# Hot-table lookups extended to the last batch block, with the lookup buffering, fetch layout and stage schedule reworked to match

A Trainium2 kernel in raw Bass, reviewed for correctness before it was run.

## The reference

~~~python
import numpy as np
import jax
import jax.numpy as jnp
def _softmax(x, axis=-1):
    return jax.nn.softmax(x, axis=axis)
def _gelu(x):
    return jax.nn.gelu(x, approximate=True)
def _silu(x):
    return jax.nn.silu(x)
def _sigmoid(x):
    return jax.nn.sigmoid(x)
def _layernorm(x, axis=-1, eps=1e-05):
    m = jnp.mean(x, axis=axis, keepdims=True)
    v = jnp.var(x, axis=axis, keepdims=True)
    return (x - m) / jnp.sqrt(v + eps)
def _scatter_add(tgt, idx, src, axis=0):
    return tgt.at[idx].add(src)
def _segment_sum(src, seg, n):
    return jax.ops.segment_sum(src, seg, n)
kernel_name = 'mk_dlrm_tower_d1_rec_r8_2fca9b'
def setup_inputs(seed: int=0):
    np.random.seed(seed)
    _w = jnp.asarray
    def _rec_inputs():
        import jax
        import jax.numpy as jnp
        _tk = jax.random.key(seed)
        dense_ctx = jax.random.normal(jax.random.fold_in(_tk, 190), (512, 16), jnp.float32)
        ids = jnp.stack([jax.random.randint(jax.random.fold_in(_tk, 200 + f), (512,), 0, v, jnp.int32) for f, v in enumerate([12500, 1000, 1000, 1250, 12500, 12500, 12500, 1000, 12500, 1000, 1250, 1250, 1000, 1250, 1000, 1000, 12500, 1250, 12500, 1250, 12500, 1250, 1250, 1000, 1000, 1250, 1250, 1250, 1250, 1250, 1000, 1000])], axis=1)
        tbl_0 = 0.05 * jax.random.normal(jax.random.fold_in(_tk, 500 + 0), (12500, 256), jnp.float32)
        tbl_1 = 0.05 * jax.random.normal(jax.random.fold_in(_tk, 500 + 1), (1000, 256), jnp.float32)
        tbl_2 = 0.05 * jax.random.normal(jax.random.fold_in(_tk, 500 + 2), (1000, 256), jnp.float32)
        tbl_3 = 0.05 * jax.random.normal(jax.random.fold_in(_tk, 500 + 3), (1250, 256), jnp.float32)
        tbl_4 = 0.05 * jax.random.normal(jax.random.fold_in(_tk, 500 + 4), (12500, 256), jnp.float32)
        tbl_5 = 0.05 * jax.random.normal(jax.random.fold_in(_tk, 500 + 5), (12500, 256), jnp.float32)
        tbl_6 = 0.05 * jax.random.normal(jax.random.fold_in(_tk, 500 + 6), (12500, 256), jnp.float32)
        tbl_7 = 0.05 * jax.random.normal(jax.random.fold_in(_tk, 500 + 7), (1000, 256), jnp.float32)
        tbl_8 = 0.05 * jax.random.normal(jax.random.fold_in(_tk, 500 + 8), (12500, 256), jnp.float32)
        tbl_9 = 0.05 * jax.random.normal(jax.random.fold_in(_tk, 500 + 9), (1000, 256), jnp.float32)
        tbl_10 = 0.05 * jax.random.normal(jax.random.fold_in(_tk, 500 + 10), (1250, 256), jnp.float32)
        tbl_11 = 0.05 * jax.random.normal(jax.random.fold_in(_tk, 500 + 11), (1250, 256), jnp.float32)
        tbl_12 = 0.05 * jax.random.normal(jax.random.fold_in(_tk, 500 + 12), (1000, 256), jnp.float32)
        tbl_13 = 0.05 * jax.random.normal(jax.random.fold_in(_tk, 500 + 13), (1250, 256), jnp.float32)
        tbl_14 = 0.05 * jax.random.normal(jax.random.fold_in(_tk, 500 + 14), (1000, 256), jnp.float32)
        tbl_15 = 0.05 * jax.random.normal(jax.random.fold_in(_tk, 500 + 15), (1000, 256), jnp.float32)
        tbl_16 = 0.05 * jax.random.normal(jax.random.fold_in(_tk, 500 + 16), (12500, 256), jnp.float32)
        tbl_17 = 0.05 * jax.random.normal(jax.random.fold_in(_tk, 500 + 17), (1250, 256), jnp.float32)
        tbl_18 = 0.05 * jax.random.normal(jax.random.fold_in(_tk, 500 + 18), (12500, 256), jnp.float32)
        tbl_19 = 0.05 * jax.random.normal(jax.random.fold_in(_tk, 500 + 19), (1250, 256), jnp.float32)
        tbl_20 = 0.05 * jax.random.normal(jax.random.fold_in(_tk, 500 + 20), (12500, 256), jnp.float32)
        tbl_21 = 0.05 * jax.random.normal(jax.random.fold_in(_tk, 500 + 21), (1250, 256), jnp.float32)
        tbl_22 = 0.05 * jax.random.normal(jax.random.fold_in(_tk, 500 + 22), (1250, 256), jnp.float32)
        tbl_23 = 0.05 * jax.random.normal(jax.random.fold_in(_tk, 500 + 23), (1000, 256), jnp.float32)
        tbl_24 = 0.05 * jax.random.normal(jax.random.fold_in(_tk, 500 + 24), (1000, 256), jnp.float32)
        tbl_25 = 0.05 * jax.random.normal(jax.random.fold_in(_tk, 500 + 25), (1250, 256), jnp.float32)
        tbl_26 = 0.05 * jax.random.normal(jax.random.fold_in(_tk, 500 + 26), (1250, 256), jnp.float32)
        tbl_27 = 0.05 * jax.random.normal(jax.random.fold_in(_tk, 500 + 27), (1250, 256), jnp.float32)
        tbl_28 = 0.05 * jax.random.normal(jax.random.fold_in(_tk, 500 + 28), (1250, 256), jnp.float32)
        tbl_29 = 0.05 * jax.random.normal(jax.random.fold_in(_tk, 500 + 29), (1250, 256), jnp.float32)
        tbl_30 = 0.05 * jax.random.normal(jax.random.fold_in(_tk, 500 + 30), (1000, 256), jnp.float32)
        tbl_31 = 0.05 * jax.random.normal(jax.random.fold_in(_tk, 500 + 31), (1000, 256), jnp.float32)
        _rk = jax.random.fold_in(_tk, 7)
        W_top1 = 0.0441942 * jax.random.normal(jax.random.fold_in(_tk, 801), (512, 512), jnp.float32)
        W_top2 = 0.0441942 * jax.random.normal(jax.random.fold_in(_tk, 802), (512, 256), jnp.float32)
        W_top3 = 0.0625 * jax.random.normal(jax.random.fold_in(_tk, 803), (256, 1), jnp.float32)
        b_top1 = jnp.zeros((512,), jnp.float32)
        b_top2 = jnp.zeros((256,), jnp.float32)
        return (dense_ctx, ids, tbl_0, tbl_1, tbl_2, tbl_3, tbl_4, tbl_5, tbl_6, tbl_7, tbl_8, tbl_9, tbl_10, tbl_11, tbl_12, tbl_13, tbl_14, tbl_15, tbl_16, tbl_17, tbl_18, tbl_19, tbl_20, tbl_21, tbl_22, tbl_23, tbl_24, tbl_25, tbl_26, tbl_27, tbl_28, tbl_29, tbl_30, tbl_31, W_top1, b_top1, W_top2, b_top2, W_top3)
    dense_ctx, ids, tbl_0, tbl_1, tbl_2, tbl_3, tbl_4, tbl_5, tbl_6, tbl_7, tbl_8, tbl_9, tbl_10, tbl_11, tbl_12, tbl_13, tbl_14, tbl_15, tbl_16, tbl_17, tbl_18, tbl_19, tbl_20, tbl_21, tbl_22, tbl_23, tbl_24, tbl_25, tbl_26, tbl_27, tbl_28, tbl_29, tbl_30, tbl_31, W_top1, b_top1, W_top2, b_top2, W_top3 = _rec_inputs()
    def _L0_rec_setup():
        import jax, jax.numpy as jnp
        import numpy as np
        B, N, D = (1024, 32, 256)
        key = jax.random.key(seed)
        x = jax.random.normal(key, (B, N, D), dtype=jnp.float32)
        return {'x': x}
    _L0_rec_all = _L0_rec_setup()
    _L0_rec_in = {k: v for k, v in _L0_rec_all.items() if k in ()}
    del _L0_rec_all
    return {'dense_ctx': dense_ctx, 'ids': ids, 'tbl_0': tbl_0, 'tbl_1': tbl_1, 'tbl_2': tbl_2, 'tbl_3': tbl_3, 'tbl_4': tbl_4, 'tbl_5': tbl_5, 'tbl_6': tbl_6, 'tbl_7': tbl_7, 'tbl_8': tbl_8, 'tbl_9': tbl_9, 'tbl_10': tbl_10, 'tbl_11': tbl_11, 'tbl_12': tbl_12, 'tbl_13': tbl_13, 'tbl_14': tbl_14, 'tbl_15': tbl_15, 'tbl_16': tbl_16, 'tbl_17': tbl_17, 'tbl_18': tbl_18, 'tbl_19': tbl_19, 'tbl_20': tbl_20, 'tbl_21': tbl_21, 'tbl_22': tbl_22, 'tbl_23': tbl_23, 'tbl_24': tbl_24, 'tbl_25': tbl_25, 'tbl_26': tbl_26, 'tbl_27': tbl_27, 'tbl_28': tbl_28, 'tbl_29': tbl_29, 'tbl_30': tbl_30, 'tbl_31': tbl_31, 'W_top1': W_top1, 'b_top1': b_top1, 'W_top2': W_top2, 'b_top2': b_top2, 'W_top3': W_top3}
def reference(dense_ctx, ids, tbl_0, tbl_1, tbl_2, tbl_3, tbl_4, tbl_5, tbl_6, tbl_7, tbl_8, tbl_9, tbl_10, tbl_11, tbl_12, tbl_13, tbl_14, tbl_15, tbl_16, tbl_17, tbl_18, tbl_19, tbl_20, tbl_21, tbl_22, tbl_23, tbl_24, tbl_25, tbl_26, tbl_27, tbl_28, tbl_29, tbl_30, tbl_31, W_top1, b_top1, W_top2, b_top2, W_top3):
    import jax
    import jax.numpy as jnp
    def _L0_rec_ref(x):
        import jax, jax.numpy as jnp
        import numpy as np
        B, N, D = (1024, 32, 256)
        b, n, d = x.shape
        iu, ju = jnp.triu_indices(n, k=1)
        dots = jnp.einsum('bnd,bmd->bnm', x, x)
        return dots[:, iu, ju]
    e = jnp.stack([tbl_0[ids[:, 0]], tbl_1[ids[:, 1]], tbl_2[ids[:, 2]], tbl_3[ids[:, 3]], tbl_4[ids[:, 4]], tbl_5[ids[:, 5]], tbl_6[ids[:, 6]], tbl_7[ids[:, 7]], tbl_8[ids[:, 8]], tbl_9[ids[:, 9]], tbl_10[ids[:, 10]], tbl_11[ids[:, 11]], tbl_12[ids[:, 12]], tbl_13[ids[:, 13]], tbl_14[ids[:, 14]], tbl_15[ids[:, 15]], tbl_16[ids[:, 16]], tbl_17[ids[:, 17]], tbl_18[ids[:, 18]], tbl_19[ids[:, 19]], tbl_20[ids[:, 20]], tbl_21[ids[:, 21]], tbl_22[ids[:, 22]], tbl_23[ids[:, 23]], tbl_24[ids[:, 24]], tbl_25[ids[:, 25]], tbl_26[ids[:, 26]], tbl_27[ids[:, 27]], tbl_28[ids[:, 28]], tbl_29[ids[:, 29]], tbl_30[ids[:, 30]], tbl_31[ids[:, 31]]], axis=1)
    z = _L0_rec_ref(e)
    z = z.reshape(z.shape[0], -1)
    h = jnp.concatenate([z, dense_ctx], axis=1)
    h = jnp.maximum(h @ W_top1 + b_top1, 0.0)
    h = jnp.maximum(h @ W_top2 + b_top2, 0.0)
    y = h @ W_top3
    return y
_drawn_inputs = setup_inputs
def setup_inputs(seed=0):
    import zlib
    import numpy as np
    out = dict(_drawn_inputs(seed))
    spreads = {'b_top1': (0.0, 0.1), 'b_top2': (0.0, 0.1)}
    factors = {}
    for name, (base, spread) in spreads.items():
        noise = np.random.default_rng([zlib.crc32(name.encode()), seed]).standard_normal(out[name].shape)
        drawn = base * np.exp(spread * noise) if base else spread * noise
        out[name] = jnp.asarray(drawn.astype(out[name].dtype))
    for name, factor in factors.items():
        out[name] = (out[name] * factor).astype(out[name].dtype)
    return out
~~~

## The kernel before

This version passed the check below.

Parts that the change does not touch are left out, as marked.

~~~python
from contextlib import ExitStack
import concourse.bass as bass
from concourse import mybir
F32 = mybir.dt.float32
I32 = mybir.dt.int32
U8 = mybir.dt.uint8
ALU = mybir.AluOpType
ACT = mybir.ActivationFunctionType
P = 128
FIELDS = 32
QUADS = P // FIELDS
BATCH = 512
DIM = 256
CHUNKS = DIM // P
GROUPS = BATCH // QUADS
SLOTS = FIELDS // QUADS
H1 = 512
H2 = 256
N1 = H1 // P
N2 = H2 // P
DENSE = 16
ROW_BYTES = DIM * 4
BLOCK = 128
BLOCKS = BATCH // BLOCK
BLOCK_GROUPS = BLOCK // QUADS
HOTS = (0, 4, 4, 0)
HOT = max(HOTS)
HOT_CHUNKS = 8
HOT_BATCH = BATCH - BLOCK
UNIT = tuple((l, b) for b in range(BLOCKS - 1) for l in range(HOT - HOTS[b + 1], HOT))
UNITS = len(UNIT)
UNIT_STEPS = HOT_CHUNKS * CHUNKS
MASKS = 3
COLD = tuple(FIELDS - hot for hot in HOTS)
OWN = tuple(QUADS * cold for cold in COLD)
BLOCK_FETCHES = tuple(BLOCK_GROUPS - hot for hot in HOTS)
FIRST_FETCH = tuple(sum(BLOCK_FETCHES[:b]) for b in range(BLOCKS))
FETCHES = sum(BLOCK_FETCHES)
PAIRS = FETCHES // 2
RING = 10
PARTS = tuple((BLOCK_GROUPS * b + first, BLOCK_GROUPS * b + end) for b in range(BLOCKS)
              for first, end in (((0, 16), (16, 32)) if b < BLOCKS - 2 else
                                 ((0, 16), (16, 24), (24, 32)) if b < BLOCKS - 1 else
                                 ((0, 8), (8, 16), (16, 24), (24, 32))))
SET = 32
SETS = BLOCK // SET
FIRST_SET = len(PARTS) - SETS
HALF = FIELDS // 2
FOURS = HALF // QUADS
PACKED = FOURS + 1
ALONE = ((3, 15, 0), (2, 11, 60))
MOVED = ((1, 7, 20, 0), (0, 3, 24, 1))
DENSE_ALONE = 104
MOVES = len(ALONE) + len(MOVED)
XT_SLOTS = 4
SINGLE = (43, 83, 109)
SP_ROWS = 320
ACT_ROWS = P * len(SINGLE) - SP_ROWS
ACT_ROW_PAIRS = range(10, 42)
LOAD = 32
GATHERED = tuple(n for n in range(FETCHES) if n not in SINGLE)
FIRST_IDLE_PASSES = (26, 36)
WIDE = H2 // QUADS
TAIL = H2 + WIDE
FIRST_PAIR = tuple(first // 2 for first in FIRST_FETCH)
SETS_AT = {PAIRS - n: what for n, what in ((7, ("h1", 0)), (6, ("turn", 0)), (5, ("h2", 0)),
# ... lines 67 to 79 left out
def dots_by_pair():
    at = {}
    for part, (_, end) in enumerate(PARTS[:-1]):
        ready = next(pair for pair in range(PAIRS) if groups_by(pair) >= end)
        if part >= FIRST_SET:
            first, pieces = ready + 1, ((0, 4), (4, 8))
        elif end == BLOCK_GROUPS * (BLOCKS - 1):
            first, pieces = ready + 2, ((0, 8),)
        elif end == BLOCK_GROUPS * (BLOCKS - 1) - 8:
            first, pieces = ready + 2, ((0, 4), (4, 8))
        else:
            first, pieces = ready + 2, ((0, 2), (2, 4), (4, 6), (6, 8))
        for i, piece in enumerate(pieces):
            at.setdefault(first + i, []).append((part, piece))
    return at
DOTS_AT = dots_by_pair()
MOVE_AT = {**{FIRST_PAIR[1] + 4 + n: ((0, n),) for n in range(MOVES)},
           **{FIRST_PAIR[2] + 4 + n: ((1, n),) for n in range(MOVES)},
           FIRST_PAIR[3] + 1: ((2, 0), (2, 1)), FIRST_PAIR[3] + 2: ((2, 2), (2, 3))}
def mlp_stages():
    at = {}
    for n in range(2 * N1):
        at.setdefault(26 + n, []).append(("h1", 0, n // 2, n % 2, 2))
    for m in range(N2):
        at.setdefault(35 + m, []).append(("h2", 0, m))
    at.setdefault(38, []).append(("y", 0))
    for m in range(N1):
        at.setdefault(FIRST_PAIR[2] + 9 + m, []).append(("h1", 1, m, 0, 1))
    for m in range(N2):
        at.setdefault(FIRST_PAIR[2] + 14, []).append(("h2", 1, m))
    at.setdefault(FIRST_PAIR[2] + 15, []).append(("y", 1))
    for m in range(N1):
        at.setdefault(FIRST_PAIR[3] + 5 + m, []).append(("h1", 2, m, 0, 1))
    for m in range(N2):
        at.setdefault(FIRST_PAIR[3] + 10, []).append(("h2", 2, m))
    at.setdefault(FIRST_PAIR[3] + 11, []).append(("y", 2))
    return at
MLP_AT = mlp_stages()
def lookups_by_pair():
    at = {}
    pair = 1
    for unit in range(UNITS):
        first = 0
        for steps in (4, 4, 4, 4) if unit % 4 in (1, 2) else (5, 5, 6):
            at[pair] = (unit, first, first + steps)
            first += steps
            pair += 1
    return at
LOOKUP_AT = lookups_by_pair()
UNIT_END = {unit: pair for pair, (unit, _, end) in LOOKUP_AT.items() if end == UNIT_STEPS}
FIRST_USE = {l: min(n for n, (table, _) in enumerate(UNIT) if table == l) for l, _ in UNIT}
UNIT_START = {unit: pair for pair, (unit, first, _) in LOOKUP_AT.items() if first == 0}
TAIL_AT = 17
LOAD_AT = {TAIL_AT: ("tail",), 1: ("table", 1, 0), 2: ("table", 1, 1), 4: ("table", 2, 0), 5: ("table", 2, 1), 7: ("table", 3, 0), 8: ("table", 3, 1), 6: ("ids", 1),
           **{10 + n: ("w1_packed", n) for n in range(PACKED)}, 16: ("w2",),
           **{24 + n: ("w1", n) for n in range(SLOTS)}}
def tower_kernel(nc, ids, single_ids, hot_ids, hot_tables, tables, dense, w1, w1_packed, w2, vectors, tail, y):
    with ExitStack() as ctx:
        def sb(name, shape, dt=F32):
            return ctx.enter_context(nc.sbuf_tensor(name, shape, dt))
        def psum(name, shape):
            return ctx.enter_context(nc.psum_tensor(name, shape, F32))
        def sem(name):
            return ctx.enter_context(nc.semaphore(name))
        ids_sb = sb("ids_sb", [P, 2, FETCHES], I32)
        idx = sb("idx", [P, FETCHES], I32)
        ident = sb("ident", [P, P])
        rows = sb("rows", [P, RING, DIM])
        single_sb = sb("single_sb", [1, 2, SP_ROWS + ACT_ROWS], I32)
        row_at = sb("row_at", [1, SP_ROWS + ACT_ROWS], I32)
        single_rows = sb("single_rows", [P, len(SINGLE), DIM])
        hot_ids_sb = sb("hot_ids_sb", [P, BLOCKS - 1, HOT, BLOCK], I32)
        hot_number_i = sb("hot_number_i", [P, HOT_CHUNKS], I32)
        hot_number = sb("hot_number", [P, HOT_CHUNKS])
        hot_sb = sb("hot_sb", [P, HOT, HOT_CHUNKS, DIM])
        mask = sb("mask", [P, MASKS, HOT_CHUNKS, BLOCK])
        hot_xt = sb("hot_xt", [P, CHUNKS, HOT_BATCH, HOT])
        xt = sb("xt", [P, XT_SLOTS, CHUNKS, 2, QUADS, FIELDS])
        last_xt = sb("last_xt", [P, BLOCKS - 1, CHUNKS, HOT, QUADS, FIELDS])
        z = sb("z", [P, SLOTS, BATCH])
# ... lines 160 to 171 left out
        adder = sb("adder", [P, SET])
        h2 = sb("h2", [P, N2, BLOCK])
        y_row = sb("y_row", [1, BATCH])
        single_u8 = single_rows[:].bitcast(U8)
        tables_u8 = tables.rearrange("r d -> (r d)").bitcast(U8)
        b1 = vec_sb[:, 0:N1]
        b2 = vec_sb[:, N1:N1 + N2]
        w3 = vec_sb[:, N1 + N2:N1 + 2 * N2]
        b2_row = tail_sb[:, 0:H2]
        w3_wide = tail_sb[:, H2:TAIL]
        xt_ps = psum("xt_ps", [P, 2, CHUNKS, 2, P])
        gram_ps = psum("gram_ps", [P, 3, 16, FIELDS])
        hot_ps = psum("hot_ps", [P, 4, BLOCK])
        act_ps = psum("act_ps", [P, 4, BLOCK])
        dve_ps = psum("dve_ps", [P, 4, BLOCK])
        h1_ps = [act_ps[:, 0, :], dve_ps[:, 0, :], act_ps[:, 1, :], dve_ps[:, 1, :]]
        h2_ps = [act_ps[:, 2, :], dve_ps[:, 2, :]]
        y_ps = dve_ps[0:1, 3, :]
        last_ps = [xt_ps[:, PAIRS % 2, 0, 0, :], hot_ps[:, 0, :]]
        last_banks = [gram_ps[:, n].rearrange("p a b -> p (a b)")[:, 0:P]
                      for n in ((len(PARTS) - 2) % 3, (len(PARTS) - 3) % 3)]
        set_sum_ps = [hot_ps[:, 2, :]] * (SETS - 1) + [last_banks[0]]
        set_turned_ps = [hot_ps[:, 3, :]] * (SETS - 1) + [last_banks[1]]
        set_h2_ps = [act_ps[:, 3, 0:WIDE]] * (SETS - 1) + [dve_ps[:, 0, 0:WIDE]]
        set_y_ps = [xt_ps[0:1, n // (SETS - 1), 0, 0, SET * n:SET * (n + 1)] for n in range(SETS)]
        ids_loaded = sem("ids_loaded")
        single_loaded = sem("single_loaded")
        hot_ids_loaded = [sem(f"hot_ids_loaded_{n}") for n in range(BLOCKS - 1)]
        hot_loaded = [[sem(f"hot_loaded_{l}_{n}") for n in range(2)] for l in range(HOT)]
        dense_loaded = sem("dense_loaded")
        w1_loaded = sem("w1_loaded")
        w1_packed_loaded = sem("w1_packed_loaded")
        z_zeroed = sem("z_zeroed")
        dense_alone_loaded = sem("dense_alone_loaded")
        moved = [sem(f"moved_{b}") for b in range(BLOCKS - 1)]
        w2_loaded = sem("w2_loaded")
        vec_loaded = sem("vec_loaded")
        idx_ready = sem("idx_ready")
# ... lines 210 to 249 left out
        z_by_quad = z[:].rearrange("p s (g q) -> p q g s", q=QUADS)
        def copy_dots(copy, quads, part, piece):
            first, end = PARTS[part]
            for q, jq in [(q, jq) for q in quads for jq in range(QUADS)][piece[0]:piece[1]]:
# ... lines 254 to 264 left out
            return last
        def copy_own(copy, pair, places):
            bank, slot = pair % 2, pair % XT_SLOTS
            if not HOTS[block_of(2 * pair)]:
# ... lines 269 to 271 left out
            return copy(xt[:, slot, :, places].rearrange("p k l q f -> p (k l) q f")[:, :, :, 0:COLD[b]],
                        xt_ps[:, bank, :, places, 0:OWN[b]].rearrange("p k l (q f) -> p (k l) q f", q=QUADS))
        def copy_shared(copy, fetch, ps, chunks, count):
            b = block_of(fetch)
            field = fetch - FIRST_FETCH[b]
            to = last_xt[:, b - 1, chunks, 0:HOTS[b]].rearrange("p k g q f -> p k (g q) f")
            return copy(to[:, :, :, field:field + count].rearrange("p k s f -> p k f s"), ps)
        def place_hot(copy, pair):
            s = QUADS * group_of(2 * pair) - BLOCK
            b = block_of(2 * pair)
            return copy(xt[:, pair % XT_SLOTS].rearrange("p k l q f -> p k (l q) f")[:, :, :, COLD[b]:FIELDS],
                        hot_xt[:, :, s:s + 2 * QUADS, HOT - HOTS[b]:HOT])
        def place_hot_last(copy, b):
            s = BLOCK * b - QUADS * HOTS[b]
            return copy(last_xt[:, b - 1, :, 0:HOTS[b]].rearrange("p k g q f -> p k (g q) f")[:, :, :, COLD[b]:FIELDS],
                        hot_xt[:, :, s:s + QUADS * HOTS[b], HOT - HOTS[b]:HOT])
        def fetch_rows(engine, kind, lo, hi):
# ... lines 289 to 291 left out
            for n, start in enumerate(starts):
                at, p = divmod(lo + n, P)
                yield engine.dma_start(single_u8[p:p + 1, at, :], tables_u8[bass.ds(start, ROW_BYTES)]
                                       ).then_inc(single_landed[at], 16)
        block = ctx.enter_context(nc.Block())
        @block.sync
        def _(sp):
            sp.dma_start(ids_sb[:], ids).then_inc(ids_loaded, 16)
            sp.dma_start(single_sb[:], single_ids).then_inc(single_loaded, 16)
            sp.wait_ge(row_at_ready, 1)
            for lo in range(0, SP_ROWS, LOAD):
                for _ in fetch_rows(sp, mybir.EngineType.SP, lo, min(lo + LOAD, SP_ROWS)):
                    pass
            sp.wait_ge(y_copied, BLOCKS + 1)
            sp.dma_start(y.rearrange("b o -> o b"), y_row[:]).then_inc(y_stored, 16)
            sp.wait_ge(y_stored, 16)
# ... lines 308 to 325 left out
        def _(pe):
# ... lines 327 to 334 left out
            def transpose_fetch(fetch):
                x = fetched(fetch)
                for k in range(CHUNKS):
                    last = nc.tensor.transpose(xt_ps[:, fetch // 2 % 2, k, fetch % 2, :], x[:, P * k:P * (k + 1)],
                                               ident[:])
                last.then_inc(transposed, 1)
            def gram_group(g, group_xt):
                part = max(n for n in range(len(PARTS)) if g >= PARTS[n][0])
# ... lines 343 to 346 left out
                for k in range(CHUNKS):
                    for q in range(QUADS):
                        x = group_xt[:, k, q, :]
                        last = nc.tensor.matmul(gram_ps[FIELDS * q:FIELDS * (q + 1), part % 3, at, :],
                                                x, x, start=(k == 0), stop=(k == CHUNKS - 1))
                last.then_inc(gram_done, 1)
            def gram_fetch(fetch):
                gram_group(group_of(fetch), xt[:, fetch // 2 % XT_SLOTS, :, fetch % 2])
            def gram_last(b):
                pe.wait_ge(hot_placed_last, sum(hot > 0 for hot in HOTS[:b + 1]))
                for n in range(HOTS[b]):
                    gram_group(BLOCK_GROUPS * (b + 1) - HOTS[b] + n, last_xt[:, b - 1, :, n])
            def wait_placed(pair):
                if HOTS[block_of(2 * pair)]:
                    pe.wait_ge(hot_placed, placed_by(pair))
            def gram_pair(pair):
                pe.wait_ge(xt_ready, pair + 1)
                wait_placed(pair)
                for place in range(2):
                    gram_fetch(2 * pair + place)
                b = block_of(2 * pair)
                if HOTS[b] and pair == last_pair(b):
                    gram_last(b)
            def look_up(unit, first, end):
                l, b = UNIT[unit]
                for step in range(first, end):
                    k, c = divmod(step, HOT_CHUNKS)
                    if step == 0:
                        pe.wait_ge(mask_ready, unit + 1)
                        if unit:
                            pe.wait_ge(hot_copied, unit)
                    if unit == FIRST_USE[l] and k == 0 and c % (HOT_CHUNKS // 2) == 0:
                        pe.wait_ge(hot_loaded[l][2 * c // HOT_CHUNKS], 16)
                    last = nc.tensor.matmul(hot_ps[:, k, :], hot_sb[:, l, c, P * k:P * (k + 1)],
                                            mask[:, unit % MASKS, c, :],
                                            start=(c == 0), stop=(c == HOT_CHUNKS - 1))
                if end == UNIT_STEPS:
                    last.then_inc(looked_up, 1)
            def idle(passes):
                for _ in range(passes):
                    nc.tensor.transpose(hot_ps[:, 0, :], ident[:], ident[:])
            def h1_part(b, m, n, count):
                if n == 0:
                    if m == 0 and b:
                        pe.wait_ge(h2_act, b)
                    elif m == 1 and b:
                        pe.wait_ge(y_copied, b)
                    elif m >= 2:
                        pe.wait_ge(h1_dve if m % 2 else h1_act, 2 * b + 1)
                if n == 0 and m == 0:
                    parts = sum(end <= BLOCK_GROUPS * (b + 1) for _, end in PARTS)
                    pe.wait_ge(z_dve, parts)
# ... lines 399 to 409 left out
                if n == count - 1:
                    last.then_inc(h1_done, 1)
            def set_h1_sums(n):
                if n == 0:
                    pe.wait_ge(dense_loaded, 16)
                    pe.wait_ge(w1_loaded, 16 * SLOTS)
                    pe.wait_ge(hot_copied, UNITS)
                elif n < SETS - 1:
                    pe.wait_ge(set_h1_act, n)
# ... lines 419 to 421 left out
                for s in range(SLOTS):
                    for m in range(N1):
                        last = nc.tensor.matmul(set_sum_ps[n][SET * m:SET * (m + 1), :], z[:, s, first:first + SET],
                                                w1_sb[:, s, P * m:P * (m + 1)],
                                                start=(s == 0), stop=(s == SLOTS - 1))
                last.then_inc(set_summed, 1)
            def set_turn(n):
                if n == SETS - 1:
                    pe.wait_ge(last_copied_dve, 1)
                else:
                    pe.wait_ge(set_copied, n + 1)
                nc.tensor.transpose(set_turned_ps[n], set_sums[:, n, :], ident[:]).then_inc(set_turned, 1)
            def set_h2(n):
                if n == 0:
                    pe.wait_ge(tail_loaded, 16)
                    pe.wait_ge(adder_ready, 1)
                    pe.wait_ge(h2_act, BLOCKS - 1)
                elif n == SETS - 1:
                    pe.wait_ge(y_copied, BLOCKS - 1)
                else:
                    pe.wait_ge(set_parts_dve, n)
# ... lines 443 to 449 left out
                for k in range(N1):
                    for t in range(QUADS):
                        last = nc.tensor.matmul(set_h2_ps[n][SET * t:SET * (t + 1), :], set_h1[:, n, k, :],
                                                w2_sb[:, k, WIDE * t:WIDE * (t + 1)],
                                                start=False, stop=(k == N1 - 1))
                last.then_inc(set_h2_done, 1)
            def set_y(n):
                pe.wait_ge(set_parts_dve, n + 1)
                nc.tensor.matmul(set_y_ps[n], set_parts[:, n:n + 1], adder[:]).then_inc(set_y_done, 1)
            def set_at(pair):
                if pair in SETS_AT:
# ... lines 461 to 467 left out
            def h2_part(b, m):
# ... lines 469 to 471 left out
                for k in (0, 2, 1, 3):
                    if m == 0 and k % 2:
                        pe.wait_ge(h1_dve, 2 * b + k // 2 + 1)
                    last = nc.tensor.matmul(h2_ps[m], w2_sb[:, k, P * m:P * (m + 1)],
                                            h1[:, k, :], start=(k == 0), stop=(k == N1 - 1))
                last.then_inc(h2_done, 1)
            def y_all(b):
                if b == 0:
                    pe.wait_ge(vec_loaded, 16)
                pe.wait_ge(h2_dve, b + 1)
                for m in reversed(range(N2)):
                    if m == 0:
                        pe.wait_ge(h2_act, b + 1)
                    last = nc.tensor.matmul(y_ps, w3[:, m:m + 1], h2[:, m, :],
                                            start=(m == N2 - 1), stop=(m == 0))
                last.then_inc(y_done, 1)
            def mlp_at(pair):
                for kind, *what in MLP_AT.get(pair, ()):
                    if kind == "h1":
                        h1_part(*what)
                    elif kind == "h2":
                        h2_part(*what)
                    else:
                        y_all(*what)
            pe.wait_ge(ident_ready, 1)
            idle(FIRST_IDLE_PASSES[0])
            for place in range(2):
                transpose_fetch(place)
            idle(FIRST_IDLE_PASSES[1])
            for pair in range(1, PAIRS - 1):
                if pair >= 2:
                    pe.wait_ge(xt_ready, pair - 1)
                for place in range(2):
                    transpose_fetch(2 * pair + place)
                if pair % 2 == 0:
                    gram_pair(pair - 2)
                    gram_pair(pair - 1)
                if pair in LOOKUP_AT:
                    look_up(*LOOKUP_AT[pair])
                mlp_at(pair)
                set_at(pair)
            gram_pair(PAIRS - 2)
            transpose_fetch(FETCHES - 2)
            x = fetched(FETCHES - 1)
            pe.wait_ge(set_h1_act, 2)
            for k in range(CHUNKS):
                last = nc.tensor.transpose(last_ps[k], x[:, P * k:P * (k + 1)], ident[:])
            last.then_inc(transposed, 1)
            pe.wait_ge(xt_ready, PAIRS)
            wait_placed(PAIRS - 1)
            gram_fetch(FETCHES - 2)
            pe.wait_ge(xt_last_dve, 1)
            pe.wait_ge(xt_last_act, 1)
            gram_fetch(FETCHES - 1)
            set_h1_sums(SETS - 2)
            set_h1_sums(SETS - 1)
            set_turn(SETS - 2)
            set_turn(SETS - 1)
            set_h2(SETS - 2)
            set_h2(SETS - 1)
            for n in range(SETS):
                set_y(n)
        def last_own(copy, k):
            return copy(xt[:, (PAIRS - 1) % XT_SLOTS, k, 1, :, 0:COLD[-1]],
                        last_ps[k][:, 0:OWN[-1]].rearrange("p (q f) -> p q f", q=QUADS))
        @block.vector
        def _(dve):
            dve.wait_ge(ids_loaded, 16)
            for lo, hi in ((0, RING + 1), (RING + 1, FETCHES)):
                nc.vector.tensor_tensor(idx[:, lo:hi], ids_sb[:, 0, lo:hi], ids_sb[:, 1, lo:hi],
                                        ALU.add).then_inc(idx_ready, 1)
            dve.wait_ge(single_loaded, 16)
            nc.vector.tensor_tensor(row_at[:], single_sb[:, 0, :], single_sb[:, 1, :],
                                    ALU.add).then_inc(row_summed, 1)
            dve.wait_ge(row_summed, 1)
            nc.vector.tensor_scalar(row_at[:], row_at[:], ROW_BYTES, None, ALU.mult).then_inc(row_at_ready, 1)
            nc.vector.memset(z_alone[:], 0.0).then_inc(z_zeroed, 1)
            nc.vector.memset(z[0:FIELDS, 0, BATCH - BLOCK:BATCH], 1.0).then_inc(z_zeroed, 1)
            dve.wait_ge(numbered, 1)
            nc.vector.tensor_copy(hot_number[:], hot_number_i[:]).then_inc(number_ready, 1)
            def make_mask(unit):
                l, b = UNIT[unit]
                if unit == 0:
                    dve.wait_ge(number_ready, 1)
                if unit == 0 or b != UNIT[unit - 1][1]:
                    dve.wait_ge(hot_ids_loaded[b], 16)
                if unit >= MASKS:
                    dve.wait_ge(looked_up, unit - MASKS + 1)
                for c in range(HOT_CHUNKS):
                    last = nc.vector.tensor_scalar(mask[:, unit % MASKS, c, :],
                                                   hot_ids_sb[:, b, l, :],
                                                   hot_number[:, c:c + 1], None, ALU.is_equal)
                last.then_inc(mask_ready, 1)
            def copy_pair(pair):
                dve.wait_ge(transposed, 2 * pair + 2)
                if HOTS[block_of(2 * pair)]:
                    copy_shared(nc.vector.tensor_copy, 2 * pair, xt_ps[:, pair % 2, :, :, OWN[block_of(2 * pair)]:P],
                                slice(0, CHUNKS), 2)
                copy_own(nc.vector.tensor_copy, pair, slice(0, 2)).then_inc(xt_ready, 1)
            def dots(part, piece):
                dve.wait_ge(gram_done, PARTS[part][1])
                last = copy_dots(nc.vector.tensor_copy, (0, 1), part, piece)
                if piece[1] == 8:
                    last.then_inc(z_dve, 1)
            def h1_relu(b, m):
                dve.wait_ge(h1_done, N1 * b + m + 1)
                nc.vector.tensor_scalar(h1[:, m, :], h1_ps[m], b1[:, m:m + 1], 0.0,
                                        ALU.add, ALU.max).then_inc(h1_dve, 1)
            def h2_relu(b):
                dve.wait_ge(h2_done, N2 * b + 2)
                nc.vector.tensor_scalar(h2[:, 1, :], h2_ps[1], b2[:, 1:2], 0.0,
                                        ALU.add, ALU.max).then_inc(h2_dve, 1)
            def y_copy(b):
                dve.wait_ge(y_done, b + 1)
                nc.vector.tensor_copy(y_row[:, BLOCK * b:BLOCK * (b + 1)], y_ps).then_inc(y_copied, 1)
            def set_sum_terms(n):
                if n == 0:
# ... lines 589 to 592 left out
            def mlp_behind(pair):
                if SETS_AT.get(pair - 1, ("", 0))[0] == "h2":
                    set_sum_terms(SETS_AT[pair - 1][1])
                for kind, b, *what in MLP_AT.get(pair - 1, ()):
                    if kind == "h1" and what[0] % 2 and what[1] == what[2] - 1:
                        h1_relu(b, what[0])
                    elif kind == "h2" and what[0] == 1:
                        h2_relu(b)
                    elif kind == "y":
                        y_copy(b)
            for pair in range(PAIRS - 1):
                if pair == 2:
                    dve.wait_ge(vec_loaded, 16)
                mlp_behind(pair)
                copy_pair(pair)
                if pair == 0:
                    make_mask(0)
                    make_mask(1)
                for unit in range(2, UNITS):
                    if pair == UNIT_START[unit] - 2:
                        make_mask(unit)
                for part, piece in DOTS_AT.get(pair, ()):
                    dots(part, piece)
                if pair == UNIT_END[UNITS - 1]:
                    dve.wait_ge(ident_ready, 1)
                    for q in range(QUADS):
                        here = slice(SET * q, SET * (q + 1))
                        nc.vector.tensor_copy(adder[here, :], ident[here, here])
                    nc.vector.tensor_copy(first_row[:], ident[:, 0:1].to_broadcast([P, SET])
                                          ).then_inc(adder_ready, 1)
            part = len(PARTS) - 1
            dve.wait_ge(transposed, FETCHES - 1)
            copy_own(nc.vector.tensor_copy, PAIRS - 1, slice(0, 1)).then_inc(xt_ready, 1)
            dve.wait_ge(transposed, FETCHES)
            last_own(nc.vector.tensor_copy, 0).then_inc(xt_last_dve, 1)
            dots(part, (0, 8))
            set_sum_terms(1)
            n = SETS - 1
            dve.wait_ge(set_summed, SETS)
            nc.vector.tensor_copy(set_sums[:, n, :], set_sum_ps[n]).then_inc(last_copied_dve, 1)
            dve.wait_ge(set_turned, SETS)
            nc.vector.tensor_scalar(set_h1[:, n].rearrange("p m s -> p (m s)"), set_turned_ps[n], 0.0, None,
                                    ALU.max).then_inc(last_h1_dve, 1)
            set_sum_terms(SETS - 2)
            set_sum_terms(SETS - 1)
            first = BLOCK * (BLOCKS - 1)
            for half, (lo, hi) in enumerate(((0, SETS - 1), (SETS - 1, SETS))):
                dve.wait_ge(set_y_done, hi)
                nc.vector.tensor_copy(y_row[:, first + SET * lo:first + SET * hi],
                                      xt_ps[0:1, half, 0, 0, SET * lo:SET * hi]).then_inc(y_copied, 1)
        @block.scalar
        def _(act):
            hot_by_row = hot_tables.rearrange("l (p c) d -> l p c d", c=HOT_CHUNKS)
            def load_table(l, n):
                half = slice(n * HOT_CHUNKS // 2, (n + 1) * HOT_CHUNKS // 2)
                act.dma_start(hot_sb[:, l, half, :], hot_by_row[l, :, half, :]).then_inc(hot_loaded[l][n], 16)
            def load_ids(b):
                act.dma_start(hot_ids_sb[:, b].rearrange("p l n -> p (l n)"),
                              hot_ids[b:b + 1, :].to_broadcast([P, HOT * BLOCK])
                              ).then_inc(hot_ids_loaded[b], 16)
            act.wait_ge(ids_loaded, 16)
# ... lines 654 to 658 left out
            act.wait_ge(z_zeroed, 1)
            act.dma_start(z_alone[DENSE_ALONE:DENSE_ALONE + DENSE, :], dense[0:DENSE, 0:BATCH - BLOCK]).then_inc(dense_alone_loaded, 16)
            act.wait_ge(z_zeroed, 2)
            act.dma_start(z[0:DENSE, 0, BATCH - BLOCK:BATCH], dense[0:DENSE, BATCH - BLOCK:BATCH]
# ... lines 663 to 677 left out
            def load_at(pair):
                if pair in LOAD_AT:
# ... lines 680 to 683 left out
                    elif kind == "ids":
                        load_ids(*what)
                    elif kind == "w1_packed":
                        act.dma_start(w1_packed_sb[:, what[0], :], w1_packed[:, what[0], :]
                                      ).then_inc(w1_packed_loaded, 16)
                    elif kind == "w1":
                        act.dma_start(w1_sb[:, what[0], :], w1[:, what[0], :]).then_inc(w1_loaded, 16)
                    elif kind == "tail":
                        act.dma_start(tail_sb[:], tail).then_inc(tail_loaded, 16)
                    else:
                        act.dma_start(w2_sb[:], w2.rearrange("(k p) n -> p k n", p=P)).then_inc(w2_loaded, 16)
            def all_rows():
                for lo in range(SP_ROWS, SP_ROWS + ACT_ROWS, LOAD):
                    yield from fetch_rows(act, mybir.EngineType.Activation, lo,
                                          min(lo + LOAD, SP_ROWS + ACT_ROWS))
            rows_left = all_rows()
            def some_rows(pair):
                if pair in ACT_ROW_PAIRS:
                    if pair == ACT_ROW_PAIRS[0]:
                        act.wait_ge(row_at_ready, 1)
                    for _ in range(ACT_ROWS // len(ACT_ROW_PAIRS)):
                        next(rows_left)
            def copy_looked_up(unit):
                l, b = UNIT[unit]
                act.wait_ge(looked_up, unit + 1)
                nc.scalar.copy(hot_xt[:, :, BLOCK * b:BLOCK * (b + 1), l], hot_ps[:, 0:CHUNKS, :]
                               ).then_inc(hot_copied, 1)
            def copy_set(n):
                act.wait_ge(set_summed, n + 1)
                nc.scalar.copy(set_sums[:, n, :], set_sum_ps[n]).then_inc(set_copied, 1)
            def set_relu(n):
                act.wait_ge(set_turned, n + 1)
                nc.scalar.activation(set_h1[:, n].rearrange("p m s -> p (m s)"), set_turned_ps[n],
                                     ACT.Relu).then_inc(set_h1_act, 1)
            def place(pair):
                if HOTS[block_of(2 * pair)]:
                    act.wait_ge(hot_copied, sum(HOTS[:block_of(2 * pair) + 1]))
                    act.wait_ge(gram_done, groups_by(pair - XT_SLOTS))
                    place_hot(nc.scalar.copy, pair).then_inc(hot_placed, 1)
                    b = block_of(2 * pair)
                    if 2 * pair == FIRST_FETCH[b]:
                        place_hot_last(nc.scalar.copy, b).then_inc(hot_placed_last, 1)
            def dots(part, piece):
                act.wait_ge(gram_done, PARTS[part][1])
                last = copy_dots(nc.scalar.copy, (2, 3), part, piece)
                if piece[1] == 8:
                    last.then_inc(z_act, 1)
            def h1_relu(b, m, wait=True):
                if wait:
                    act.wait_ge(h1_done, N1 * b + m + 1)
                nc.scalar.activation(h1[:, m, :], h1_ps[m], ACT.Relu, bias=b1[:, m:m + 1]).then_inc(h1_act, 1)
            def h2_relu(b):
                act.wait_ge(h2_done, N2 * b + 1)
                nc.scalar.activation(h2[:, 0, :], h2_ps[0], ACT.Relu, bias=b2[:, 0:1]).then_inc(h2_act, 1)
            def mlp_behind(pair):
                for kind, b, *what in MLP_AT.get(pair - 1, ()):
                    if kind == "h1" and what[0] % 2 == 0 and what[1] == what[2] - 1:
                        h1_relu(b, what[0])
                    elif kind == "h2" and what[0] == 0:
                        h2_relu(b)
                if pair - 1 in SETS_AT:
                    kind, n = SETS_AT[pair - 1]
                    if kind == "h1":
                        copy_set(n)
                    elif kind == "turn":
                        set_relu(n)
            for pair in range(PAIRS - 1):
                mlp_behind(pair)
                for unit in range(UNITS):
                    if UNIT_END[unit] == pair - 1:
                        copy_looked_up(unit)
                place(pair + 1)
                if pair == 2:
                    act.wait_ge(vec_loaded, 16)
                for part, piece in DOTS_AT.get(pair, ()):
                    dots(part, piece)
                for b, n in MOVE_AT.get(pair, ()):
                    move_dots(b, n)
                load_at(pair)
                some_rows(pair)
            part = len(PARTS) - 1
            act.wait_ge(transposed, FETCHES)
            last_own(nc.scalar.copy, 1).then_inc(xt_last_act, 1)
            dots(part, (0, 8))
            copy_set(SETS - 2)
            set_relu(SETS - 2)
def interaction_weights(w_top1, b_top1, order):
    import numpy as np
    out = np.zeros((QUADS, FIELDS, SLOTS, w_top1.shape[1]), w_top1.dtype)
    number = np.zeros((FIELDS, FIELDS), np.int64)
    i, j = np.triu_indices(FIELDS, k=1)
    number[i, j] = number[j, i] = np.arange(len(i))
    out[j // SLOTS, i, j % SLOTS] = w_top1[number[order[i], order[j]]]
    out[0, :DENSE, 0] = w_top1[len(i):]
    out[0, DENSE, 0] = b_top1
    return out.reshape(P, SLOTS, -1)
def packed_weights(w_top1, order):
    import numpy as np
    out = np.zeros((P, PACKED, w_top1.shape[1]), w_top1.dtype)
    number = np.zeros((FIELDS, FIELDS), np.int64)
    i, j = np.triu_indices(FIELDS, k=1)
# ... lines 785 to 798 left out
def kernel(**inputs):
# ... lines 800 to 839 left out
    args = [nc.dram_tensor(name, x.shape, mybir.dt.from_np(x.dtype), kind="ExternalInput").ap()
            for name, x in arrays.items()]
    y = nc.dram_tensor("y", (BATCH, 1), F32, kind="ExternalOutput").ap()
# ... lines 843 to 846 left out
~~~

## The change

The change gives the last batch block two fields served by one-hot matmuls instead of row gathers. That removes two indirect fetches, so `FETCHES` goes from 120 to 118. The last block's final two groups are assembled from shared rows in `last_xt`, as in the middle blocks, with matching tail copies and a closing `gram_last`. Lookup results alternate between the two halves of `hot_ps`, so a new unit need not wait for the previous unit's copy. The MLP stages and last-block gram products are re-timed for the shorter pair sequence.

~~~diff
--- before.py
+++ after.py
@@ -22,9 +22,9 @@
 ROW_BYTES = DIM * 4
 BLOCK = 128
 BLOCKS = BATCH // BLOCK
 BLOCK_GROUPS = BLOCK // QUADS
-HOTS = (0, 4, 4, 0)
+HOTS = (0, 4, 4, 2)
 HOT = max(HOTS)
 HOT_CHUNKS = 8
 HOT_BATCH = BATCH - BLOCK
 UNIT = tuple((l, b) for b in range(BLOCKS - 1) for l in range(HOT - HOTS[b + 1], HOT))
@@ -105,22 +105,23 @@
     at.setdefault(38, []).append(("y", 0))
     for m in range(N1):
         at.setdefault(FIRST_PAIR[2] + 9 + m, []).append(("h1", 1, m, 0, 1))
     for m in range(N2):
-        at.setdefault(FIRST_PAIR[2] + 14, []).append(("h2", 1, m))
-    at.setdefault(FIRST_PAIR[2] + 15, []).append(("y", 1))
+        at.setdefault(FIRST_PAIR[3] + 2, []).append(("h2", 1, m))
+    at.setdefault(FIRST_PAIR[3] + 3, []).append(("y", 1))
     for m in range(N1):
-        at.setdefault(FIRST_PAIR[3] + 5 + m, []).append(("h1", 2, m, 0, 1))
+        at.setdefault(FIRST_PAIR[3] + 4 + m, []).append(("h1", 2, m, 0, 1))
     for m in range(N2):
-        at.setdefault(FIRST_PAIR[3] + 10, []).append(("h2", 2, m))
-    at.setdefault(FIRST_PAIR[3] + 11, []).append(("y", 2))
+        at.setdefault(FIRST_PAIR[3] + 9, []).append(("h2", 2, m))
+    at.setdefault(FIRST_PAIR[3] + 10, []).append(("y", 2))
     return at
 MLP_AT = mlp_stages()
 def lookups_by_pair():
     at = {}
     pair = 1
     for unit in range(UNITS):
         first = 0
+        pair = pair if unit < UNITS - 2 else max(pair, 31)
         for steps in (4, 4, 4, 4) if unit % 4 in (1, 2) else (5, 5, 6):
             at[pair] = (unit, first, first + steps)
             first += steps
             pair += 1
@@ -129,9 +130,9 @@
 UNIT_END = {unit: pair for pair, (unit, _, end) in LOOKUP_AT.items() if end == UNIT_STEPS}
 FIRST_USE = {l: min(n for n, (table, _) in enumerate(UNIT) if table == l) for l, _ in UNIT}
 UNIT_START = {unit: pair for pair, (unit, first, _) in LOOKUP_AT.items() if first == 0}
 TAIL_AT = 17
-LOAD_AT = {TAIL_AT: ("tail",), 1: ("table", 1, 0), 2: ("table", 1, 1), 4: ("table", 2, 0), 5: ("table", 2, 1), 7: ("table", 3, 0), 8: ("table", 3, 1), 6: ("ids", 1),
+LOAD_AT = {TAIL_AT: ("tail",), 1: ("table", 1, 0), 2: ("table", 1, 1), 4: ("table", 2, 0), 5: ("table", 2, 1), 7: ("table", 3, 0), 8: ("table", 3, 1), 6: ("ids", 1), 9: ("ids", 2),
            **{10 + n: ("w1_packed", n) for n in range(PACKED)}, 16: ("w2",),
            **{24 + n: ("w1", n) for n in range(SLOTS)}}
 def tower_kernel(nc, ids, single_ids, hot_ids, hot_tables, tables, dense, w1, w1_packed, w2, vectors, tail, y):
     with ExitStack() as ctx:
@@ -187,8 +188,9 @@
         h1_ps = [act_ps[:, 0, :], dve_ps[:, 0, :], act_ps[:, 1, :], dve_ps[:, 1, :]]
         h2_ps = [act_ps[:, 2, :], dve_ps[:, 2, :]]
         y_ps = dve_ps[0:1, 3, :]
         last_ps = [xt_ps[:, PAIRS % 2, 0, 0, :], hot_ps[:, 0, :]]
+        last_shared_ps = [xt_ps[:, PAIRS % 2, 0:1, 0:1, OWN[-1]:P], hot_ps[:, 0:1, OWN[-1]:P].unsqueeze(1)]
         last_banks = [gram_ps[:, n].rearrange("p a b -> p (a b)")[:, 0:P]
                       for n in ((len(PARTS) - 2) % 3, (len(PARTS) - 3) % 3)]
         set_sum_ps = [hot_ps[:, 2, :]] * (SETS - 1) + [last_banks[0]]
         set_turned_ps = [hot_ps[:, 3, :]] * (SETS - 1) + [last_banks[1]]
@@ -372,13 +374,13 @@
                 for step in range(first, end):
                     k, c = divmod(step, HOT_CHUNKS)
                     if step == 0:
                         pe.wait_ge(mask_ready, unit + 1)
-                        if unit:
-                            pe.wait_ge(hot_copied, unit)
+                        if unit > 1:
+                            pe.wait_ge(hot_copied, unit - 1)
                     if unit == FIRST_USE[l] and k == 0 and c % (HOT_CHUNKS // 2) == 0:
                         pe.wait_ge(hot_loaded[l][2 * c // HOT_CHUNKS], 16)
-                    last = nc.tensor.matmul(hot_ps[:, k, :], hot_sb[:, l, c, P * k:P * (k + 1)],
+                    last = nc.tensor.matmul(hot_ps[:, CHUNKS * (unit % 2) + k, :], hot_sb[:, l, c, P * k:P * (k + 1)],
                                             mask[:, unit % MASKS, c, :],
                                             start=(c == 0), stop=(c == HOT_CHUNKS - 1))
                 if end == UNIT_STEPS:
                     last.then_inc(looked_up, 1)
@@ -502,9 +504,11 @@
                 if pair >= 2:
                     pe.wait_ge(xt_ready, pair - 1)
                 for place in range(2):
                     transpose_fetch(2 * pair + place)
-                if pair % 2 == 0:
+                if pair > FIRST_PAIR[3]:
+                    gram_pair(pair - 1)
+                elif pair % 2 == 0:
                     gram_pair(pair - 2)
                     gram_pair(pair - 1)
                 if pair in LOOKUP_AT:
                     look_up(*LOOKUP_AT[pair])
@@ -522,8 +526,9 @@
             gram_fetch(FETCHES - 2)
             pe.wait_ge(xt_last_dve, 1)
             pe.wait_ge(xt_last_act, 1)
             gram_fetch(FETCHES - 1)
+            gram_last(BLOCKS - 1)
             set_h1_sums(SETS - 2)
             set_h1_sums(SETS - 1)
             set_turn(SETS - 2)
             set_turn(SETS - 1)
@@ -533,8 +538,10 @@
                 set_y(n)
         def last_own(copy, k):
             return copy(xt[:, (PAIRS - 1) % XT_SLOTS, k, 1, :, 0:COLD[-1]],
                         last_ps[k][:, 0:OWN[-1]].rearrange("p (q f) -> p q f", q=QUADS))
+        def last_shared(copy, k):
+            return copy_shared(copy, FETCHES - 1, last_shared_ps[k], slice(k, k + 1), 1)
         @block.vector
         def _(dve):
             dve.wait_ge(ids_loaded, 16)
             for lo, hi in ((0, RING + 1), (RING + 1, FETCHES)):
@@ -621,11 +628,14 @@
                     nc.vector.tensor_copy(first_row[:], ident[:, 0:1].to_broadcast([P, SET])
                                           ).then_inc(adder_ready, 1)
             part = len(PARTS) - 1
             dve.wait_ge(transposed, FETCHES - 1)
+            copy_shared(nc.vector.tensor_copy, FETCHES - 2, xt_ps[:, (PAIRS - 1) % 2, :, 0:1, OWN[-1]:P],
+                        slice(0, CHUNKS), 1)
             copy_own(nc.vector.tensor_copy, PAIRS - 1, slice(0, 1)).then_inc(xt_ready, 1)
             dve.wait_ge(transposed, FETCHES)
-            last_own(nc.vector.tensor_copy, 0).then_inc(xt_last_dve, 1)
+            last_own(nc.vector.tensor_copy, 0)
+            last_shared(nc.vector.tensor_copy, 0).then_inc(xt_last_dve, 1)
             dots(part, (0, 8))
             set_sum_terms(1)
             n = SETS - 1
             dve.wait_ge(set_summed, SETS)
@@ -705,9 +715,10 @@
                         next(rows_left)
             def copy_looked_up(unit):
                 l, b = UNIT[unit]
                 act.wait_ge(looked_up, unit + 1)
-                nc.scalar.copy(hot_xt[:, :, BLOCK * b:BLOCK * (b + 1), l], hot_ps[:, 0:CHUNKS, :]
+                half = slice(CHUNKS * (unit % 2), CHUNKS * (unit % 2 + 1))
+                nc.scalar.copy(hot_xt[:, :, BLOCK * b:BLOCK * (b + 1), l], hot_ps[:, half, :]
                                ).then_inc(hot_copied, 1)
             def copy_set(n):
                 act.wait_ge(set_summed, n + 1)
                 nc.scalar.copy(set_sums[:, n, :], set_sum_ps[n]).then_inc(set_copied, 1)
@@ -762,9 +773,10 @@
                 load_at(pair)
                 some_rows(pair)
             part = len(PARTS) - 1
             act.wait_ge(transposed, FETCHES)
-            last_own(nc.scalar.copy, 1).then_inc(xt_last_act, 1)
+            last_own(nc.scalar.copy, 1)
+            last_shared(nc.scalar.copy, 1).then_inc(xt_last_act, 1)
             dots(part, (0, 8))
             copy_set(SETS - 2)
             set_relu(SETS - 2)
 def interaction_weights(w_top1, b_top1, order):
~~~

## The check

The check is the build for the chip, then a run in the instruction-level simulator with its race detector on. The run must end, and the outputs must be finite and agree with the reference within bounds. The ways it can end:

A. it passes
B. a data race: two accesses to the same memory (SBUF, PSUM or DRAM) that nothing orders, a PSUM bank conflict among them
C. a semaphore race: a wait that different increments can meet, or an increment or clear that is not ordered with a wait and can change what the wait sees
D. deadlock or hang: instructions wait on each other for ever, whether the build finds the cycle, the simulator stops, or the run times out
E. NaN or inf turns up in an output or on the way
F. wrong values: finite, but they differ from the reference by more than the check allows
G. a read of memory that was never written or still holds another tile's data, or an access out of bounds
H. the build refuses the kernel: no space, an operand or instruction that the hardware rules do not allow, or a check of the builder such as low-precision accumulation
I. the chip stops the program with an error

## The review, before the run

**Counts after the change.** `UNITS`=10, `COLD`=(32,28,28,30), `OWN[-1]`=120, `FIRST_FETCH`=(0,32,60,88), `FETCHES`=118, `PAIRS`=59, `FIRST_PAIR[3]`=44. Lookups end at pairs 3, 7, 11, 14, 17, 21, 25, 28, 33, 37.

**`hot_ps`: least trusted.** The tensor is `[P, 4, BLOCK]` in fp32, so 4·128·4 = 2048 bytes per partition. That is exactly one PSUM bank. TensorE writes it in `look_up`, and ScalarE reads it in `copy_looked_up`.
- The old wait, `hot_copied >= unit`, kept TensorE out of the bank until the previous copy was done.
- The new wait is `if unit > 1: pe.wait_ge(hot_copied, unit - 1)`, with output at `CHUNKS * (unit % 2) + k`. By address this is correct: unit n overwrites unit n-2, which has been copied.
- By bank it is not. Unit n writes one half while ScalarE may still read unit n-1 from the other half, on all 128 partitions.

Concrete case, units 0 and 1:
- Unit 0 ends at pair 3, and ScalarE copies `hot_ps[:, 0:2]` in its iteration 4.
- TensorE starts unit 1 in iteration 4, into `hot_ps[:, 2:4]`, with no `hot_copied` wait at all.
- Its other waits do not cover the copy. `mask_ready >= 2` comes from VectorE at pair 0. `xt_ready` is also VectorE's. `hot_loaded[1]` belongs to DMAs that ScalarE issued in iterations 1 and 2. Block 0 has no `hot_placed` wait.

Nothing orders the read and the write. The Trainium skill's PSUM page says two engines in one bank and quadrant collide even at disjoint columns, and that guarding must be by bank.

The rest of the kernel follows that rule:
- `set_h1_sums(0)` waits `hot_copied, UNITS` although the old lookups never touched column 2.
- `h1_part` with m=2 waits for the m=0 ReLU in the same bank.
- VectorE and ScalarE split the gram banks by quadrant.

**Accumulation in `hot_ps`: safe.** Each k finishes its eight steps before the next `start`. No other TensorE write enters the bank during pairs 1–37.

**Masks and ids: safe.** `make_mask(8)` and `make_mask(9)` run at pairs 29 and 32. Slot reuse waits `looked_up` 6 and 7. `("ids", 2)` sits at the free key 9.

**Placement: safe.** `place(44)` runs in ScalarE iteration 43 and needs `hot_copied` 10, reached in iteration 38. `hot_placed_last` reaches 3, as `gram_last(3)` requires. The `hot_xt` slice for the final groups is 376:384 with l=2:4, which is in range.

**`last_xt`: safe.** Fetches 88–117 fill fields 0–29 of index 2, and ScalarE fills 30–31. The tail copies precede the increments of `xt_ready`, `xt_last_dve` and `xt_last_act` on their own engines. `gram_last` follows all three waits.

**Gram order: safe.** Iteration 44 does pairs 42 and 43, iterations 45–57 do pairs 44–56, and pair 57 comes after the loop. `gram_done` reaches 128 with the two extra groups. Each bank `part % 3` has been read before it is reused.

**MLP and sets: no cycle found.** `h2`/`y` of block 1 move to 46 and 47, before `h1` of block 2 at 48–51. `h2`/`y` of block 2 are at 53 and 54. `set_h2(0)`, at 54 if the `SETS_AT` pattern continues, needs `h2_act` 3, which ScalarE gives in iteration 54.

**`xt_ps` tail: safe.** Fetch 116 uses bank 0. Fetch 117 uses bank 1 and `hot_ps[:, 0]`, after `xt_ready` 58 and `set_h1_act` 2.

**Smaller doubts.**
- `copy_own` now takes its hot path with `slice(0, 1)`, merging `(k l)` over a size-one dimension.
- `unsqueeze(1)` is new here.
- The host packing and `last_pair` are not shown and must accept a hot count of 2 in the last block.

Numerics are unchanged, since one-hot selection returns the table row.

Chances: A 0.20, B 0.67, C 0.01, D 0.03, E 0.01, F 0.03, G 0.02, H 0.03, I 0.00.

Forecast: B

## The result

The version failed with a data race.

~~~text
PsumBankConflict: PSUM bank conflict (core 0): PE WRITE(hot_ps) and the earlier Activation READ(hot_ps) both use PSUM bank 5, partitions 0-31, and nothing orders them: the earlier instruction is Activation instruction #9 and engine PE is only synchronized with Activation instructions through #0. Two engines may not access one 2048-byte PSUM bank within the same 32-partition quadrant at the same time, reads included and whether or not their bytes overlap (here partitions 0-127 on Activation and 0-127 on PE): the bank is one single-ported RAM per partition and the hardware does not arbitrate. On trn2 the NEFF runs to completion and NRT reports TRAINIUM_NC_ERROR_TYPE_PSUM_COLLISION (NRT_EXEC_COMPLETED_WITH_ERR, code 1004), a colliding read can return corrupted data and a colliding Activation or DVE write is mostly dropped; measured for every pairing of a PE write, an Activation read or write and a DVE read or write in one block, clean across quadrants and across banks. Order the two with a semaphore wait, or put them on different banks. (neuron-cc's scheduler fences such pairs, in a pass concourse does not run; Tile serializes the accesses to each PSUM bank.)
Prior Instruction I-4128 : ACT TensorCopy wait:S[looked_up]>=1 out=[dt.float32@hot_xt_set:[[3072, 128], [1536, 2], [4, 128]]] in=[dt.float32@hot_ps_set:[[512, 128], [1, 256]]]  update:S[hot_copied]++1
Current Instruction I-1675 :  PE Matmult wait:S[hot_loaded_1_0]>=16 out=[dt.float32@hot_ps_set+256:[[512, 128], [1, 128]]] in=[dt.float32@mask_set+1024:[[3072, 128], [1, 128]], dt.float32@hot_sb_set+2048:[[8192, 128], [1, 128]]] start_tensor_calc=True stop_tensor_calc=False tile_size=(128, 128) tile_position=(0, 0) 
~~~

## The repair

A later version passed the same check. Against the failing version:

~~~diff
--- before.py
+++ after.py
@@ -87,19 +87,19 @@
             first, pieces = ready + 2, ((0, 8),)
         elif end == BLOCK_GROUPS * (BLOCKS - 1) - 8:
             first, pieces = ready + 2, ((0, 4), (4, 8))
         else:
             first, pieces = ready + 2, ((0, 2), (2, 4), (4, 6), (6, 8))
         for i, piece in enumerate(pieces):
             at.setdefault(first + i, []).append((part, piece))
     return at
 DOTS_AT = dots_by_pair()
-MOVE_AT = {**{FIRST_PAIR[1] + 4 + n: ((0, n),) for n in range(MOVES)},
+MOVE_AT = {**{FIRST_PAIR[1] + 5 + n: ((0, n),) for n in range(MOVES)},
            **{FIRST_PAIR[2] + 4 + n: ((1, n),) for n in range(MOVES)},
            FIRST_PAIR[3] + 1: ((2, 0), (2, 1)), FIRST_PAIR[3] + 2: ((2, 2), (2, 3))}
 def mlp_stages():
     at = {}
     for n in range(2 * N1):
         at.setdefault(26 + n, []).append(("h1", 0, n // 2, n % 2, 2))
     for m in range(N2):
         at.setdefault(35 + m, []).append(("h2", 0, m))
     at.setdefault(38, []).append(("y", 0))
@@ -369,23 +369,23 @@
                 b = block_of(2 * pair)
                 if HOTS[b] and pair == last_pair(b):
                     gram_last(b)
             def look_up(unit, first, end):
                 l, b = UNIT[unit]
                 for step in range(first, end):
                     k, c = divmod(step, HOT_CHUNKS)
                     if step == 0:
                         pe.wait_ge(mask_ready, unit + 1)
-                        if unit > 1:
-                            pe.wait_ge(hot_copied, unit - 1)
+                        if unit:
+                            pe.wait_ge(hot_copied, unit)
                     if unit == FIRST_USE[l] and k == 0 and c % (HOT_CHUNKS // 2) == 0:
                         pe.wait_ge(hot_loaded[l][2 * c // HOT_CHUNKS], 16)
-                    last = nc.tensor.matmul(hot_ps[:, CHUNKS * (unit % 2) + k, :], hot_sb[:, l, c, P * k:P * (k + 1)],
+                    last = nc.tensor.matmul(hot_ps[:, k, :], hot_sb[:, l, c, P * k:P * (k + 1)],
                                             mask[:, unit % MASKS, c, :],
                                             start=(c == 0), stop=(c == HOT_CHUNKS - 1))
                 if end == UNIT_STEPS:
                     last.then_inc(looked_up, 1)
             def idle(passes):
                 for _ in range(passes):
                     nc.tensor.transpose(hot_ps[:, 0, :], ident[:], ident[:])
             def h1_part(b, m, n, count):
                 if n == 0:
@@ -710,20 +710,19 @@
             def some_rows(pair):
                 if pair in ACT_ROW_PAIRS:
                     if pair == ACT_ROW_PAIRS[0]:
                         act.wait_ge(row_at_ready, 1)
                     for _ in range(ACT_ROWS // len(ACT_ROW_PAIRS)):
                         next(rows_left)
             def copy_looked_up(unit):
                 l, b = UNIT[unit]
                 act.wait_ge(looked_up, unit + 1)
-                half = slice(CHUNKS * (unit % 2), CHUNKS * (unit % 2 + 1))
-                nc.scalar.copy(hot_xt[:, :, BLOCK * b:BLOCK * (b + 1), l], hot_ps[:, half, :]
+                nc.scalar.copy(hot_xt[:, :, BLOCK * b:BLOCK * (b + 1), l], hot_ps[:, 0:CHUNKS, :]
                                ).then_inc(hot_copied, 1)
             def copy_set(n):
                 act.wait_ge(set_summed, n + 1)
                 nc.scalar.copy(set_sums[:, n, :], set_sum_ps[n]).then_inc(set_copied, 1)
             def set_relu(n):
                 act.wait_ge(set_turned, n + 1)
                 nc.scalar.activation(set_h1[:, n].rearrange("p m s -> p (m s)"), set_turned_ps[n],
                                      ACT.Relu).then_inc(set_h1_act, 1)
             def place(pair):
~~~

## Which parts matter

Each of these was run through the same check:

- only the part of the repair at lines 96 to 96 (from `MOVE_AT = {**{FIRST_PAIR[1] + 4 + n: ((0, n),) for n in range(MOVES)},`) of the failing version: failed with a data race, as before
- only the part of the repair at lines 378 to 382 (from `if unit > 1:`) of the failing version: read memory that it had not written, or went out of bounds ("RuntimeError: Attempt to read data for psum tensor hot_ps (id: 3) accessed memory that's uninitialized")
- only the part of the repair at lines 719 to 720 (from `half = slice(CHUNKS * (unit % 2), CHUNKS * (unit % 2 + 1))`) of the failing version: failed with a data race, as before
- the repair without its part at lines 96 to 96 (from `MOVE_AT = {**{FIRST_PAIR[1] + 4 + n: ((0, n),) for n in range(MOVES)},`) of the failing version: passed the check
- the repair without its part at lines 378 to 382 (from `if unit > 1:`) of the failing version: failed with a data race, as before
- the repair without its part at lines 719 to 720 (from `half = slice(CHUNKS * (unit % 2), CHUNKS * (unit % 2 + 1))`) of the failing version: read memory that it had not written, or went out of bounds ("RuntimeError: Attempt to read data for psum tensor hot_ps (id: 3) accessed memory that's uninitialized")

## Why

**The fault.** `hot_ps = psum("hot_ps", [P, 4, BLOCK])` in fp32 takes 4·128·4 = 2048 bytes per partition, exactly one PSUM bank. The change alternates lookup results between columns 0:2 and 2:4 of that bank. It also relaxes the guard to `if unit > 1: pe.wait_ge(hot_copied, unit - 1)`. That guard protects addresses: unit n overwrites only what unit n-2 left, and that has been copied. It does not protect the bank, because unit n may write one half while ScalarE still reads unit n-1 from the other.

**How the message arises.** The two instructions printed can be identified by their operands.
- The ScalarE read starts at offset 0 of `hot_ps`, covers 256 columns and waits `looked_up >= 1`. That is `copy_looked_up(0)`, reading columns 0:2.
- The matmul writes at `hot_ps_set+256`, which is column index 2. Its mask offset 1024 is mask slot 1, chunk 0 (8·128 elements per slot). Its table offset 2048 is `l = 1`, chunk 0 (8·256 elements per table). Its wait on `hot_loaded_1_0` fits `FIRST_USE[1]`. It is the first step of unit 1.

`UNIT_END[0]` is 3, so ScalarE copies unit 0 in its trip for pair 4. `LOOKUP_AT[4]` starts unit 1 in TensorE's trip for the same pair. For unit 1 the new condition is false, so no wait on `hot_copied` exists. TensorE's waits before that matmul, such as `mask_ready`, `xt_ready` and `hot_loaded`, do not follow the copy. The checker accordingly finds TensorE synchronised with ScalarE only through instruction #0, while the copy is #9.

**What the repair does.** It restores `if unit: pe.wait_ge(hot_copied, unit)`, so a unit's first matmul waits until the previous unit's copy has finished. The increment sits on the copy itself (`.then_inc(hot_copied, 1)`), so this is a real ordering and a cure.

The repair also returns the matmul output to `hot_ps[:, k, :]` and the copy source to `hot_ps[:, 0:CHUNKS, :]`. These two must move together:
- With only lines 378 to 382 repaired, the matmuls write columns 0:2 while the copy still reads 2:4 for odd units, and the run ends on an uninitialised read. The repair without lines 719 to 720 fails the same way.
- With only lines 719 to 720 repaired, the relaxed wait remains, and so does the race. The repair without lines 378 to 382 also races.

The `MOVE_AT` line has nothing to do with the failure. Alone it leaves the race, and the repair without it passes.

**Not settled.** Lines 378 to 382 hold both the wait and the matmul's output column, and no run separates them. Restoring only the wait and keeping the alternating halves in both places should also order the pair (not run), though the second half would then gain nothing. Using another bank would need space elsewhere: `xt_ps` takes two banks, `gram_ps` three, and `hot_ps`, `act_ps` and `dve_ps` one each, which is all eight. Which units after unit 1 also lack an order is not shown either; later `hot_placed` waits may cover some of them.

## On a chip

It could do harm when the two accesses overlap in time: the run would be expected to end with status 1004, and the ScalarE copy could return corrupted values, so wrong embeddings could enter `hot_xt`. This rests on the Trainium skill's PSUM page, which measured such collisions on trn2 even at disjoint columns of one bank, and on the tool message, which says the same.

## The review in hindsight

The review forecast B and named the cause, down to the pair of accesses that the tool printed. The deciding step was working out the size of the tensor, "4·128·4 = 2048 bytes per partition. That is exactly one PSUM bank", before judging the relaxed wait. It granted that the wait is correct by address and then asked the question again by bank.

It then chose the one unit that had a `hot_copied` wait before the change and has none after it, unit 1, and went through TensorE's other waits (`mask_ready`, `xt_ready`, `hot_loaded[1]`) to show that none of them follows the copy.

It gave B only 0.67 after closing the routes it listed by which the pair could have been ordered, which is cautious but not a flaw in the reasoning. Outside `hot_ps`, the areas it called safe, such as the `last_xt` assembly and the new gram order, were kept by the repair shown here, and that version passed.

## What to carry to other kernels

When a PSUM buffer is split in two so that a producer can run ahead of its reader, compute its bytes per partition first. If both halves lie in one 2048-byte bank and the engines touch the same quadrants, the halves are not independent, and the wait must cover the previous reader as if there were one buffer. When a wait is loosened, check the trip where its condition is false, and follow every other wait of that engine to see whether any implies the one removed. Producer and consumer indexing must be changed or reverted together, as the uninitialised reads in the partial runs show.
